# A change to a kernel

A Trainium2 kernel in Tile for eight cores. Each change is traced through the code before it is run; then its result is given, and at the end why.

## The inputs

From the reference program:

~~~python
kernel_name = 'mk_adaln_d1_jaxref_r8_4c51af'
~~~

The reference program's inputs, by name, type and shape, before any split over the cores:

~~~text
L0_attn_x: bfloat16 [1, 2048, 256]
L0_attn_in_proj_w: bfloat16 [1160, 256]
L0_attn_conv_w: bfloat16 [640, 4]
L0_attn_conv_b: bfloat16 [640]
L0_attn_dt_bias: bfloat16 [8]
L0_attn_A_log: bfloat16 [8]
L0_attn_D: bfloat16 [8]
L0_attn_norm_w: bfloat16 [512]
L0_attn_out_proj_w: bfloat16 [256, 512]
L0_ffn_router_w: bfloat16 [256, 64]
L0_ffn_router_bias: bfloat16 [64]
L0_ffn_wg: bfloat16 [64, 256, 64]
L0_ffn_wu: bfloat16 [64, 256, 64]
L0_ffn_wd: bfloat16 [64, 64, 256]
L0_ffn_swg: bfloat16 [2, 256, 256]
L0_ffn_swu: bfloat16 [2, 256, 256]
L0_ffn_swd: bfloat16 [2, 256, 256]
L0_c: bfloat16 [1, 256]
L0_wmod: bfloat16 [256, 1536]
~~~

## The kernel

This version passes the check below.

~~~python
import contextlib
import numpy as np
import ml_dtypes
import concourse.bass as bass
from concourse import mybir
from concourse.libnrt import PhysicalAddress
from concourse.replica_groups import get_dma_mask_from_physical, logical_to_physical_core_id
BF = mybir.dt.bfloat16
F32 = mybir.dt.float32
ACT = mybir.ActivationFunctionType
ALU = mybir.AluOpType
NC8 = 8
ALL = [list(range(NC8))]
def input_shard_spec():
    return {}
def _tables():
    i = np.arange(128)
    ident = np.eye(128, dtype=np.float32)
    U = (i[:, None] > i[None, :]).astype(np.float32)
    V = (i[:, None] <= i[None, :]).astype(np.float32)
    one = np.ones((128, 128), np.float32)
    dup = ident[:, 64:128]
    nhi = i % 16
    dm = (np.arange(16)[None, :] == nhi[:, None]).astype(np.float32)
    cb = np.concatenate([ident, dup, U, V, one, V, dm], axis=1).astype(ml_dtypes.bfloat16)
    core = np.zeros((NC8, 128, 130), np.float32)
    jj = i // 16
    for r in range(NC8):
        core[r, :, 0] = float(r > 0)
        core[r, :, 1] = (jj < r)
        for k in range(NC8):
            core[r, k, 2:130] = ((jj < k) & (k < r))
    return cb, core
def kernel(tc, ins, outs):
    nc = tc.nc
    cb_np, core_np = _tables()
    cb_d = nc.inline_tensor(cb_np, name="k_cb")
    core_d = nc.inline_tensor(core_np, name="k_core")
    out = outs[0]
    x_d = ins["L0_attn_x"]
    pools = []
    def mkpool(**kw):
        p = tc.tile_pool(**kw)
        pools.append(p)
        return p.__enter__()
    cst = mkpool(name="cst", bufs=1)
    wk = mkpool(name="wk", bufs=1)
    act_pool = mkpool(name="actp", bufs=14)
    sg_pool = mkpool(name="sgp", bufs=3)
    ps = mkpool(name="ps", bufs=6, space=bass.MemoryType.PSUM)
    pa = mkpool(name="pa", bufs=1, space=bass.MemoryType.PSUM)
    dr = mkpool(name="dr", bufs=1, space=bass.MemoryType.DRAM)
    def psum(shape, dt=F32):
        return ps.tile(shape, dt, tag="b", name="psb")
    V = nc.vector
    S = nc.scalar
    G = nc.gpsimd
    T = nc.tensor
    def mm(o, l, r, start, stop):
        return T.matmul(o, l, r, start=start, stop=stop)
    SY = nc.sync
    BID = mybir.EngineType
    stack = contextlib.ExitStack()
    stack.enter_context(tc.manual_schedule(engines={BID.PE, BID.DVE, BID.Activation, BID.SP, BID.Pool}))
    S.preload_act_table_set("natural_log_exp_and_others")
    cT = cst.tile([128, 2], BF, name="cT")
    S.dma_start(cT[:], ins["L0_c"][0, :].rearrange("(k p) -> p k", p=128))
    cw = cst.tile([128, 5, 4], BF, name="cw")
    S.dma_start(cw[:], ins["L0_attn_conv_w"][:, :].rearrange("(t p) k -> p t k", p=128))
    cbA = cst.tile([128, 192], BF, name="cbA")
    S.dma_start(cbA[:], cb_d[:, 0:192])
    ident = cbA[:, 0:128]
    identx = cbA[:, 0:192]
    wmod = cst.tile([128, 2, 1536], BF, name="wmod")
    wm_v = ins["L0_wmod"][:, :].rearrange("(k p) m -> p k m", p=128)
    win = cst.tile([128, 9, 256], BF, name="win")
    ipw = ins["L0_attn_in_proj_w"]
    pid = SY.partition_id()
    xt = wk.tile([128, 2, 256], BF, name="xt")
    SY.dma_start(xt[:], x_d[0, bass.ds(pid * 256, 256), :].rearrange("(t p) d -> p t d", p=128))
    xh = wk.tile([4, 256], BF, name="xh")
    SY.dma_start(xh[:], x_d[0, bass.ds((pid * 256 + 2044) % 2048, 4), :])
    SY.dma_start(win[:, 4:9, :], ipw[512:1152, :].rearrange("(t p) d -> p t d", p=128))
    wdtr = cst.tile([8, 256], BF, name="wdtr")
    SY.dma_start(wdtr[:], ipw[1152:1160, :])
    cbB = cst.tile([128, 528], BF, name="cbB")
    SY.dma_start(win[:, 0:4, :], ipw[0:512, :].rearrange("(t p) d -> p t d", p=128))
    SY.dma_start(cbB[:], cb_d[:, 192:720])
    Ub = cbB[:, 0:128]
    Vb = cbB[:, 128:256]
    dm = cbB[:, 512:528]
    onesb = cbB[:, 256:384]
    core = cst.tile([128, 130], F32, name="core")
    SY.dma_start(core[:], core_d[bass.ds(pid, 1), :, :].rearrange("a p c -> p (a c)"))
    flag = core[:, 0:1]
    valid = core[:, 1:2]
    sel = core[0:8, 2:130]
    SY.dma_start(wmod[:, :, 512:1536], wm_v[:, :, 512:1536])
    wor = cst.tile([128, 2, 512], BF, name="wor")
    SY.dma_start(wor[:], ins["L0_attn_out_proj_w"][:, :].rearrange("(t p) e -> p t e", p=128))
    rw = cst.tile([128, 2, 64], BF, name="rw")
    SY.dma_start(rw[:], ins["L0_ffn_router_w"][:, :].rearrange("(p k) e -> p k e", k=2))
    swg = cst.tile([128, 2, 2, 256], BF, name="swg")
    SY.dma_start(swg[:], ins["L0_ffn_swg"][:, :, :].rearrange("s (p k) h -> p s k h", k=2))
    swu = cst.tile([128, 2, 2, 256], BF, name="swu")
    SY.dma_start(swu[:], ins["L0_ffn_swu"][:, :, :].rearrange("s (p k) h -> p s k h", k=2))
    hv = cst.tile([128, 3, 8], BF, name="hv")
    G.dma_start(hv[:, 1, :], ins["L0_attn_A_log"][:].partition_broadcast(128))
    cbr = cst.tile([1, 640], BF, name="cbr")
    G.dma_start(cbr[:], ins["L0_attn_conv_b"][:].unsqueeze(0))
    G.dma_start(hv[:, 0, :], ins["L0_attn_dt_bias"][:].partition_broadcast(128))
    G.dma_start(wmod[:, :, 0:512], wm_v[:, :, 0:512])
    NCH = 8
    EC = 64 // NCH
    wgs, wus, wds = [], [], []
    for c in range(NCH):
        wgs.append(cst.tile([128, EC, 2, 64], BF, name=f"wg{c}"))
        wus.append(cst.tile([128, EC, 2, 64], BF, name=f"wu{c}"))
        wds.append(cst.tile([128, EC // 2, 256], BF, name=f"wd{c}"))
    def load_gu0(c):
        es = slice(c * EC, (c + 1) * EC)
        return [SY.dma_start(wgs[c][:], ins["L0_ffn_wg"][es, :, :].rearrange("e (p k) f -> p e k f", k=2))]
    def load_gu1(c):
        es = slice(c * EC, (c + 1) * EC)
        return [SY.dma_start(wus[c][:], ins["L0_ffn_wu"][es, :, :].rearrange("e (p k) f -> p e k f", k=2))]
    def load_gu(c):
        return load_gu0(c) + load_gu1(c)
    def load_d(c):
        es = slice(c * EC, (c + 1) * EC)
        return [SY.dma_start(wds[c][:], ins["L0_ffn_wd"][es, :, :].rearrange("(i a) f d -> (a f) i d", a=2))]
    acc = [pa.tile([128, 512], F32, name=f"acc{t}") for t in range(2)]
    warm = cst.tile([128, 512], BF, name="warm")
    V.memset(warm[:], 0.0)
    onesr_t = cst.tile([1, 128], BF, name="onesr_t")
    V.memset(onesr_t[:], 1.0)
    onesr = onesr_t[:]
    epsb = cst.tile([128, 2], F32, name="epsb")
    V.memset(epsb[:, 0:1], 1e-5)
    V.memset(epsb[:, 1:2], 1e-6)
    lw = wk.tile([128, 8, 112], BF, name="lw")
    V.memset(lw[:], 0.0)
    lw1 = wk.tile([128, 8, 112], BF, name="lw1")
    V.memset(lw1[:], 0.0)
    def dummy(n, cols=512):
        for _ in range(n):
            mm(acc[1][:, 0:cols], warm[:, 0:128], warm[:, 0:cols], True, True)
    def gated(d, name):
        tc.add_manual_dep(d.ins, name, mybir.DependencyInfo(mybir.DependencyClass.Sync, mybir.DependencyReason.DATA), reason="order")
    recvA = wk.tile([8, 8], F32, name="recvA")
    colA = tc.collective(replica_groups=ALL, shared_outs=[recvA[:]], sems=1)
    ccA = colA.__enter__()
    dummy(9)
    csl = cst.tile([128, 4, 2], F32, name="csl")
    S.activation(csl[:, 0, :], cT[:], ACT.Exp, scale=-1.0)
    V.tensor_scalar_add(csl[:, 1, :], csl[:, 0, :], 1.0)
    V.reciprocal(csl[:, 2, :], csl[:, 1, :])
    cs = cst.tile([128, 2], BF, name="cs")
    V.tensor_mul(cs[:], csl[:, 2, :], cT[:])
    csb = cst.tile([128, 2, 128], BF, name="csb")
    md = cst.tile([128, 12], F32, name="md")
    mdp = cst.tile([128, 4], F32, name="mdp")
    def modmm(m, mps):
        sec = m // 2
        for k in range(2):
            if sec in (3, 4):
                l = wmod[:, k, sec * 256 + (m % 2):(sec + 1) * 256:2]
            else:
                l = wmod[:, k, m * 128:(m + 1) * 128]
            mm(mps[:, m:m + 1], l, cs[:, k:k + 1], k == 0, k == 1)
    dg = cst.tile([128, 4, 4, 128], BF, name="dg")
    dgx = cst.tile([128, 4, 192], BF, name="dgx")
    cwf = cst.tile([128, 5, 4], F32, name="cwf")
    def mkdg(eng, ft, k):
        o, i = (dg[:, ft, k, :], ident) if ft < 4 else (dgx[:, k, :], identx)
        if eng is S:
            S.mul(o, i, cwf[:, ft, k:k + 1])
        else:
            eng.tensor_scalar_mul(o, i, cwf[:, ft, k:k + 1])
    V.tensor_copy(cwf[:], cw[:])
    for k in range(4):
        mkdg(V, 0, k)
    for k in range(4):
        mkdg(S, 1, k)
    for ft in (2, 3):
        for k in range(4):
            mkdg(G, ft, k)
    G.dma_start(hv[:, 2, :], ins["L0_attn_D"][:].partition_broadcast(128))
    nwT = cst.tile([128, 4], BF, name="nwT")
    G.dma_start(nwT[:], ins["L0_attn_norm_w"][:].rearrange("(t p) -> p t", p=128))
    rb = cst.tile([128, 64], BF, name="rb")
    G.dma_start(rb[:], ins["L0_ffn_router_bias"][:].partition_broadcast(128))
    G.tensor_copy(csb[:], cs[:].unsqueeze(2).to_broadcast([128, 2, 128]))
    An = cst.tile([128, 8], F32, name="An")
    S.activation(An[:], hv[:, 1, :], ACT.Exp)
    z = wk.tile([128, 2, 256], BF, name="z")
    zh = wk.tile([4, 256], BF, name="zh")
    st1 = wk.tile([128, 3, 6], F32, name="st1")
    ag1 = wk.tile([128, 3, 4], F32, name="ag1")
    winT = cst.tile([128, 2, 1160], BF, name="winT")
    wtp = [psum([128, 640], BF) for _ in range(2)]
    dummy(1)
    for kd in (1, 0):
        p = wtp[kd]
        for j, t in enumerate(range(4, 9)):
            T.transpose(p[:, j * 128:(j + 1) * 128], win[:, t, kd * 128:(kd + 1) * 128], ident)
    dummy(1)
    wdp = psum([128, 2, 8], BF)
    for kd in range(2):
        T.transpose(wdp[:, kd, :], wdtr[:, kd * 128:(kd + 1) * 128], ident[0:8, 0:8])
    V.bn_stats(st1[:, 0, :], xt[:, 0, :])
    V.bn_stats(st1[:, 1, :], xt[:, 1, :])
    V.bn_aggr(ag1[:, 0, 0:2], st1[:, 0, :])
    V.bn_aggr(ag1[:, 1, 0:2], st1[:, 1, :])
    V.bn_stats(st1[0:4, 2, :], xh[:])
    V.bn_aggr(ag1[0:4, 2, 0:2], st1[0:4, 2, :])
    S.activation(ag1[:, 0:2, 2], ag1[:, 0:2, 1], ACT.Ln, bias=epsb[:, 0:1])
    S.activation(ag1[:, 0:2, 3], ag1[:, 0:2, 2], ACT.Exp, scale=-0.5)
    S.activation(ag1[0:4, 2, 2:3], ag1[0:4, 2, 1:2], ACT.Ln, bias=epsb[0:4, 0:1])
    S.activation(ag1[0:4, 2, 3:4], ag1[0:4, 2, 2:3], ACT.Exp, scale=-0.5)
    V.tensor_copy(winT[:, 1, 512:1152], wtp[1][:])
    for t in range(2):
        V.tensor_scalar(z[:, t, :], xt[:, t, :], ag1[:, t, 0:1], ag1[:, t, 3:4], ALU.subtract, ALU.mult)
    V.tensor_scalar(zh[:], xh[:], ag1[0:4, 2, 0:1], ag1[0:4, 2, 3:4], ALU.subtract, ALU.mult)
    S.copy(winT[:, 0, 512:1152], wtp[0][:])
    hT = wk.tile([128, 2, 260], BF, name="hT")
    mps = psum([128, 12])
    for m in range(4):
        modmm(m, mps)
    dummy(1)
    hp_ = [psum([128, 260], BF) for _ in range(2)]
    for t in range(2):
        for kd in range(2):
            T.transpose(hp_[kd][:, 4 + t * 128:4 + (t + 1) * 128], z[:, t, kd * 128:(kd + 1) * 128], ident)
    for kd in range(2):
        T.transpose(hp_[kd][:, 0:4], zh[:, kd * 128:(kd + 1) * 128], ident[0:4, 0:4])
    gate_p = []
    def gateT(kd):
        p = psum([128, 512], BF)
        for t in range(4):
            T.transpose(p[:, t * 128:(t + 1) * 128], win[:, t, kd * 128:(kd + 1) * 128], ident)
        gate_p.append(p)
    for t in range(2):
        mm(acc[t][:], onesr, cbr[:, 0:512], True, False)
        gateT(t)
    V.tensor_scalar_add(mdp[:, 0:2], mps[:, 2:4], 1.0)
    V.tensor_copy(md[:, 0:4], mps[:, 0:4])
    V.tensor_copy(winT[:, :, 1152:1160], wdp[:])
    V.tensor_scalar(hT[:, 0, 0:260], hp_[0][:, 0:260], mdp[:, 0:1], md[:, 0:1], ALU.mult, ALU.add)
    S.activation(hT[:, 1, 0:260], hp_[1][:, 0:260], ACT.Identity, bias=md[:, 1:2], scale=mdp[:, 1:2])
    dps = psum([128, 2, 8])
    for t in range(2):
        for kd in range(2):
            mm(dps[:, t, :], hT[:, kd, 4 + t * 128:4 + (t + 1) * 128], winT[:, kd, 1152:1160], kd == 0, False)
        mm(dps[:, t, :], onesr, hv[0:1, 0, :], False, True)
    ub = wk.tile([128, 5, 260], BF, name="ub")
    up = {}
    def umm(ft):
        p = psum([128, 260])
        for kd in range(2):
            mm(p[:, 0:259], winT[:, kd, 512 + ft * 128:512 + (ft + 1) * 128], hT[:, kd, 1:260], kd == 0, kd == 1)
        up[ft] = p
    def uev(ft, eng):
        (S.copy if eng is S else V.tensor_copy)(ub[:, ft, 0:259], up[ft][:, 0:259])
    for ft in range(5):
        umm(ft)
    dtw = wk.tile([128, 6, 2, 8], F32, name="dtw")
    aH = wk.tile([128, 2, 8], BF, name="aH")
    S.activation(dtw[:, 1], dps[:], ACT.Abs)
    S.activation(dtw[:, 2], dtw[:, 1], ACT.Exp, scale=-1.0)
    S.activation(dtw[:, 3], dtw[:, 2], ACT.Ln, bias=1.0)
    for k in range(4):
        mkdg(V, 4, k)
    V.tensor_copy(winT[:, 0, 0:512], gate_p[0][:])
    V.tensor_copy(winT[:, 1, 0:512], gate_p[1][:])
    V.scalar_tensor_tensor(dtw[:, 4], dps[:], 0.0, dtw[:, 3], ALU.max, ALU.add)
    V.scalar_tensor_tensor(aH[:, 1::-1, :], dtw[:, 4], -1.0, An[:].unsqueeze(1).to_broadcast([128, 2, 8]), ALU.mult, ALU.mult)
    dt = dtw[:, 4]
    abf = aH[:, 1::-1, :]
    uev(0, S)
    uev(1, S)
    uev(2, S)
    uev(3, V)
    uev(4, V)
    def convx(t, fts):
        for ft in fts:
            for k in range(4):
                mm(acc[t][:, ft * 128:(ft + 1) * 128], ub[:, ft, t * 128 + k:t * 128 + k + 128], dg[:, ft, k, :], False, k == 3 and ft == 3)
    xs = wk.tile([128, 2, 512], BF, name="xs")
    xd = wk.tile([128, 2, 512], BF, name="xd")
    Bs = wk.tile([128, 2, 64], BF, name="Bs")
    eps_ = psum([128, 42])
    aHf = aH[:].rearrange("p a h -> p (a h)")
    mm(eps_[:, 0:16], Ub, aHf[:, 0:16], True, False)
    mm(eps_[:, 16:24], Ub, aHf[:, 8:16], False, False)
    mm(eps_[:, 8:16], onesb, aHf[:, 0:8], False, False)
    mm(eps_[:, 32:40], onesb, aHf[:, 0:8], False, False)
    mm(eps_[:, 24:32], onesb, aHf[:, 8:16], False, False)
    mm(eps_[:, 32:40], onesb, aHf[:, 8:16], False, False)
    for hh in range(2):
        mm(eps_[hh * 64:(hh + 1) * 64, 40:41], cbr[0:1, 576:640], onesr[:, 0:1], False, True)
    wE = wk.tile([128, 4, 8], F32, name="wE")
    wgt = wk.tile([128, 3, 8], F32, name="wgt")
    atot = wk.tile([1, 8], F32, name="atot")
    S.activation(wE[:], eps_[:, 0:32].rearrange("p (a h) -> p a h", a=4), ACT.Exp)
    S.copy(atot[:], eps_[0:1, 32:40])
    S.preload_act_table_set("silu_and_others")
    (sA,) = ccA.sems
    iA = ccA.remote_dma_broadcast_einops(recvA[:], atot[:], remote_sem=sA, repeat="R p c -> S (R p) c")
    ccA.wait_inc(sA, iA, acquire=[recvA[:]])
    colA.__exit__(None, None, None)
    V.tensor_scalar_mul(ub[:, :, 0:3], ub[:, :, 0:3], flag)
    wgi = V.tensor_mul(wgt[:, 1::-1, :], wE[:, 0:2], dt[:, ::-1, :])
    aU = wk.tile([128, 2, 8, 128], BF, name="aU")
    def mkaU(E, t):
        E.tensor_mul(aU[:, t], Ub.unsqueeze(1).to_broadcast([128, 8, 128]), abf[:, t, :].unsqueeze(2).to_broadcast([128, 8, 128]))
    mkaU(G, 0)
    convx(1, (0, 1, 2, 3))
    pB = psum([128, 2, 64])
    for t in range(2):
        for k in range(4):
            mm(pB[:, t, :], ub[:, 4, t * 128 + k:t * 128 + k + 128], dgx[:, k, 0:64], k == 0, False)
        mm(pB[:, t, :], onesr, cbr[:, 512:576], False, True)
    convx(0, (0, 1, 2, 3))
    def silux(t, hf):
        c = slice(hf * 256, hf * 256 + 256)
        S.activation(xs[:, t, c], acc[t][:, c], ACT.Silu)
    def mkxd(t, hf):
        c = slice(hf * 256, hf * 256 + 256)
        V.tensor_mul(xd[:, t, c].rearrange("p (h q) -> p h q", h=4), xs[:, t, c].rearrange("p (h q) -> p h q", h=4),
                     wgt[:, t, hf * 4:hf * 4 + 4].unsqueeze(2).to_broadcast([128, 4, 64]))
    cbC = cst.tile([128, 1], F32, name="cbC")
    V.tensor_copy(cbC[:], eps_[:, 40:41])
    V.tensor_mul(wgt[:, 2, :], wE[:, 2, :], dt[:, 0, :])
    dmv = cst.tile([128, 16], BF, name="dmv")
    V.tensor_scalar_mul(dmv[:], dm, valid)
    mkaU(V, 1)
    silux(1, 0)
    silux(1, 1)
    mkxd(1, 0)
    mkxd(1, 1)
    pC = psum([128, 256])
    for k in range(4):
        mm(pC[:], dgx[:, k, 64:192], ub[:, 4, k:k + 256], k == 0, k == 3)
    sg = wk.tile([128, 4, 256], BF, name="sg")
    sg_p = []
    for i2 in range(2):
        p = psum([128, 2, 256])
        for i in range(2):
            ft = i2 * 2 + i
            for kd in range(2):
                mm(p[:, i, :], winT[:, kd, ft * 128:(ft + 1) * 128], hT[:, kd, 4:260], kd == 0, kd == 1)
        sg_p.append(p)
    S.activation(Bs[:], pB[:], ACT.Silu)
    silux(0, 0)
    silux(0, 1)
    mkxd(0, 0)
    mkxd(0, 1)
    CT = wk.tile([128, 256], BF, name="CT")
    BT = wk.tile([64, 256], BF, name="BT")
    S.activation(CT[:], pC[:], ACT.Silu, bias=cbC[:, 0:1])
    for i2 in range(2):
        S.activation(sg[:, i2 * 2:i2 * 2 + 2, :], sg_p[i2][:], ACT.Silu)
    S.preload_act_table_set("natural_log_exp_and_others")
    sp = [psum([64, 256]) for _ in range(2)]
    for hf in range(2):
        c = slice(hf * 256, hf * 256 + 256)
        for t in (1, 0):
            mm(sp[hf][:], Bs[:, t, :], xd[:, t, c], t == 1, t == 0)
    mps2 = psum([128, 12])
    for m in range(4, 10):
        modmm(m, mps2)
    xdt = wk.tile([128, 2, 512], BF, name="xdt")
    xD = wk.tile([128, 2, 512], BF, name="xD")
    def mkx(o, t, w):
        G.tensor_mul(o[:, t, :].rearrange("p (h q) -> p h q", h=8), xs[:, t, :].rearrange("p (h q) -> p h q", h=8),
                     w.unsqueeze(2).to_broadcast([128, 8, 64]))
    mkx(xdt, 1, dt[:, 1, :])
    mkx(xD, 1, hv[:, 2, :])
    recvS = wk.tile([128, 4, 512], BF, name="recvS")
    colS = tc.collective(replica_groups=ALL, shared_outs=[recvS[:]], sems=1)
    ccS = colS.__enter__()
    mkx(xdt, 0, dt[:, 0, :])
    pBT = psum([64, 256], BF)
    for t in range(2):
        T.transpose(pBT[:, t * 128:(t + 1) * 128], Bs[:, t, :], ident)
    st_sb = wk.tile([64, 512], BF, name="st_sb")
    for hf in range(2):
        ev = V.tensor_copy(st_sb[:, hf * 256:hf * 256 + 256], sp[hf][:])
    (sS,) = ccS.sems
    iS = ccS.remote_dma_broadcast_einops(recvS[:], st_sb[:], remote_sem=sS, repeat="R (b a) c -> S (R a) b c", sizes={"a": 16})
    ccS.wait_inc(sS, iS, acquire=[recvS[:]])
    colS.__exit__(None, None, None)
    swd = cst.tile([128, 4, 256], BF, name="swd")
    stream = []
    def push(ds, after=None):
        for d in ds:
            if len(stream) >= 3:
                gated(d, stream[-3].ins.name)
            if after is not None:
                gated(d, after.ins.name)
                after = None
            stream.append(d)
    push(load_gu(0), wgi)
    push([SY.dma_start(swd[:], ins["L0_ffn_swd"][:, :, :].rearrange("s (q p) d -> p (s q) d", p=128))])
    push(load_d(0))
    push(load_gu(1), ev)
    for c in range(2, NCH - 1):
        push(load_gu(c))
        if c > 2:
            push(load_d(c - 2))
    V.tensor_copy(md[:, 4:10], mps2[:, 4:10])
    V.tensor_copy(BT[:], pBT[:])
    V.tensor_scalar_add(mdp[:, 2:4], md[:, 8:10], 1.0)
    ga = cst.tile([128, 3, 2], F32, name="ga")
    g_ = md[:, 4:6]
    V.tensor_scalar(ga[:, 0, :], g_, 0.0, 0.5, ALU.is_ge, ALU.subtract)
    V.scalar_tensor_tensor(ga[:, 1, :], g_, -1.0, g_, ALU.mult, ALU.max)
    V.tensor_scalar(ga[:, 1, :], ga[:, 1, :], 0.25, 2.0, ALU.max, ALU.mult)
    mkx(xD, 0, hv[:, 2, :])
    xdp = wk.tile([128, 1, 512], BF, name="xdp")
    mkx(xdp, 0, wgt[:, 2, :])
    wps = psum([128, 8])
    mm(wps[:], sel, recvA[:], True, True)
    wx = wk.tile([128, 8], F32, name="wx")
    S.activation(wx[:], wps[:], ACT.Exp)
    L0 = wk.tile([128, 8, 128], BF, name="L0")
    L1 = wk.tile([128, 8, 128], BF, name="L1")
    M0 = wk.tile([128, 8, 128], BF, name="M0")
    M1 = wk.tile([128, 8, 128], BF, name="M1")
    sdo = wk.tile([128, 4, 256], BF, name="sdo")
    Cp = wk.tile([128, 4, 256], BF, name="Cp")
    for i2 in range(2):
        p = psum([128, 2, 256])
        for j in range(2):
            h = (i2 * 2 + j) * 2
            for t in range(2):
                for hh in range(2):
                    mm(p[hh * 64:(hh + 1) * 64, j, t * 128:(t + 1) * 128], abf[:, t, h + hh:h + hh + 1].to_broadcast([128, 64]), Vb, True, True)
        S.activation(sdo[:, i2 * 2:i2 * 2 + 2, :], p[:], ACT.Exp)
    nwf = cst.tile([128, 4], F32, name="nwf")
    G.tensor_copy(nwf[:], nwT[:])
    gp = psum([128, 2, 128])
    for t in range(2):
        for a in range(2):
            mm(gp[a * 64:(a + 1) * 64, t, :], BT[:, t * 128 + a * 64:t * 128 + (a + 1) * 64], CT[0:64, t * 128:(t + 1) * 128], True, True)
    Gm = wk.tile([128, 2, 128], BF, name="Gm")
    V.tensor_mul(ga[:, 2, :], ga[:, 0, :], ga[:, 1, :])
    V.tensor_mul(Gm[:], gp[:], Vb.unsqueeze(1).to_broadcast([128, 2, 128]))
    dga = cst.tile([128, 2, 128], BF, name="dga")
    for kh in range(2):
        V.tensor_scalar_mul(dga[:, kh, :], ident, ga[:, 2, kh:kh + 1])
    wx1 = wk.tile([128, 8], F32, name="wx1")
    V.tensor_mul(wx1[:], wx[:], wE[:, 3, :])
    V.tensor_mul(lw[:, :, 48:64], dmv[:].unsqueeze(1).to_broadcast([128, 8, 16]), wx[:].unsqueeze(2).to_broadcast([128, 8, 16]))
    V.tensor_mul(lw1[:, :, 48:64], dmv[:].unsqueeze(1).to_broadcast([128, 8, 16]), wx1[:].unsqueeze(2).to_broadcast([128, 8, 16]))
    for t in range(2):
        ts_ = slice(t * 128, (t + 1) * 128)
        G.tensor_mul(Cp[:, :, ts_], sdo[:, :, ts_], CT[:, ts_].unsqueeze(1).to_broadcast([128, 4, 128]))
    def mkM(t, hq):
        c = slice(hq * 4, hq * 4 + 4)
        V.tensor_mul((M0, M1)[t][:, c], (L0, L1)[t][:, c], Gm[:, t, :].unsqueeze(1).to_broadcast([128, 4, 128]))
    for t in range(2):
        for hq in range(2):
            p = psum([128, 4, 128])
            for j in range(4):
                for a in range(2):
                    mm(p[a * 64:(a + 1) * 64, j, :], aU[:, t, hq * 4 + j, a * 64:(a + 1) * 64], Vb, True, True)
            S.activation((L0, L1)[t][:, hq * 4:hq * 4 + 4, :], p[:], ACT.Exp)
            mkM(t, hq)
    gath = wk.tile([128, 2, 8, 256], BF, name="gath")
    for r in range(8):
        G.memset(gath[:, :, r, :], 0.0)
    yps = [psum([128, 4, 128]) for _ in range(2)]
    sin_p = psum([128, 4, 64])
    sin = wk.tile([128, 4, 64], BF, name="sin")
    yf = wk.tile([128, 2, 4, 128], BF, name="yf")
    ysq = wk.tile([128, 2, 4, 128], BF, name="ysq")
    woT = cst.tile([128, 4, 256], BF, name="woT")
    for t in range(2):
        for i in range(4):
            for a in range(2):
                mm(yps[t][a * 64:(a + 1) * 64, i, :], xD[:, t, i * 128 + a * 64:i * 128 + (a + 1) * 64], ident, i == 0, False)
    wop = []
    for e2 in range(2):
        p = acc[e2][:].rearrange("p (j c) -> p j c", j=2)
        for j in range(2):
            for kh in range(2):
                for a in range(2):
                    mm(p[a * 64:(a + 1) * 64, j, kh * 128:(kh + 1) * 128], wor[:, kh, (e2 * 2 + j) * 128 + a * 64:(e2 * 2 + j) * 128 + (a + 1) * 64], dga[:, kh, :], j == 0 and kh == 0, j == 1 and kh == 1)
        wop.append(p)
    def wev(e2, j):
        S.mul(woT[:, e2 * 2 + j, :], wop[e2][:, j, :], nwf[:, e2 * 2 + j:e2 * 2 + j + 1])
    wev(0, 0)
    wev(0, 1)
    wev(1, 0)
    def states(o, w, first):
        for i in range(4):
            for b in range(4):
                for hh in range(2):
                    h = 2 * i + hh
                    mm(o[hh * 64:hh * 64 + 64, i, :], w[:, h, 48 - b * 16:112 - b * 16], recvS[:, b, h * 64:(h + 1) * 64], first and b == 0, b == 3 and (first or i == 3))
    states(sin_p, lw, True)
    V.tensor_copy(sin[:], sin_p[:])
    sin1_p = psum([128, 4, 64])
    sin1 = wk.tile([128, 4, 64], BF, name="sin1")
    def ydiag(t, s_, m_):
        for i in range(4):
            for hh in range(2):
                h = i * 2 + hh
                mm(yps[t][hh * 64:(hh + 1) * 64, i, :], xdt[:, s_, h * 64:(h + 1) * 64], m_(h), False, False)
    def yoff(t):
        for i in range(4):
            for hh in range(2):
                q = slice(hh * 64, (hh + 1) * 64)
                mm(yps[t][q, i, :], (sin[q, i, :], sin1[q, i, :])[t], Cp[q, i, t * 128:(t + 1) * 128], False, i == 3)
    z2 = wk.tile([128, 2, 256], BF, name="z2")
    rr = wk.tile([128, 2, 2], F32, name="rr")
    onec = onesb[:, 0:1]
    h2T = wk.tile([128, 2, 256], BF, name="h2T")
    st2 = wk.tile([128, 2, 6], F32, name="st2")
    ag2 = wk.tile([128, 2, 4], F32, name="ag2")
    x1 = wk.tile([128, 2, 256], F32, name="x1")
    gb = cst.tile([128, 4, 256], F32, name="gb")
    def vsum(t):
        for i in range(4):
            for a in range(2):
                q = slice(a * 64, (a + 1) * 64)
                mm(acc[t][q, 320:321], ysq[:, t, i, q], onec, i == 0, i == 3)
    def oproj(t, r=range(4)):
        for i in r:
            for a in range(2):
                q = slice(a * 64, (a + 1) * 64)
                mm(op[t][q, :], yf[:, t, i, q], woT[:, i, :], i == 0, i == 3)
    def rstd(t):
        S.activation(rr[:, 0, t:t + 1], acc[t][:, 320:321], ACT.Ln, bias=epsb[:, 1:2], scale=1.0 / 512)
        S.activation(rr[:, 1, t:t + 1], rr[:, 0, t:t + 1], ACT.Exp, scale=-0.5)
    def res(t):
        V.scalar_tensor_tensor(x1[:, t, :], op[t][:], rr[:, 1, t:t + 1], xt[:, t, :], ALU.mult, ALU.add)
        V.bn_stats(st2[:, t, :], x1[:, t, :])
        V.bn_aggr(ag2[:, t, 0:2], st2[:, t, :])
    def rstd2(t):
        S.activation(ag2[:, t, 2:3], ag2[:, t, 1:2], ACT.Ln, bias=epsb[:, 0:1])
        S.activation(ag2[:, t, 3:4], ag2[:, t, 2:3], ACT.Exp, scale=-0.5)
    def mkz(t):
        V.tensor_scalar(z2[:, t, :], x1[:, t, :], ag2[:, t, 0:1], ag2[:, t, 3:4], ALU.subtract, ALU.mult)
    def trz(t):
        for k in range(2):
            if t == 0:
                T.transpose(h2p[t][k], z2[:, t, k::2], ident)
            else:
                for a in range(2):
                    mm(h2p[t][k][a * 64:(a + 1) * 64], z2[:, t, k + 128 * a:128 * (a + 1):2], ident, True, True)
    def evz(t):
        c = slice(t * 128, (t + 1) * 128)
        V.tensor_scalar(h2T[:, 0, c], h2p[t][0], mdp[:, 2:3], md[:, 6:7], ALU.mult, ALU.add)
        if t == 0:
            V.bn_aggr(ag2[:, 1, 0:2], st2[:, 1, :])
        S.activation(h2T[:, 1, c], h2p[t][1], ACT.Identity, bias=md[:, 7:8], scale=mdp[:, 3:4])
    def logits(t):
        for k in range(2):
            for a in range(2):
                q = slice(a * 64, (a + 1) * 64)
                mm(lps[t][q, :], h2T[:, k, t * 128 + a * 64:t * 128 + (a + 1) * 64], rw[:, k, :], k == 0, k == 1)
    def expl(t):
        V.reduce_max(sm[t][:, 9:10], lps[t], axis=mybir.AxisListType.X, negate=True)
        S.activation(lb[t][:, 1, :], lps[t], ACT.Exp, bias=sm[t][:, 9:10])
        V.tensor_add(lb[t][:, 0, :], lps[t], rb[:])
    def idle(n):
        for _ in range(n):
            mm(acc[1][:, 0:256], warm[:, 0:128], warm[:, 0:256], True, True)
    ydiag(0, 0, lambda h: M0[:, h, :])
    for hh in range(2):
        mm(sin1_p[hh * 64:(hh + 1) * 64, :, :], Bs[:, 0, :], xdp[:, 0, :].rearrange("p (i a q) -> p a i q", i=4, a=2)[:, hh], True, False)
    states(sin1_p, lw1, False)
    S.copy(sin1[:], sin1_p[:])
    wev(1, 1)
    yoff(0)
    ydiag(1, 1, lambda h: M1[:, h, :])
    V.tensor_mul(yf[:, 0], yps[0][:], sg[:, :, 0:128])
    V.tensor_mul(ysq[:, 0], yf[:, 0], yf[:, 0])
    yoff(1)
    op = [psum([128, 256]) for _ in range(2)]
    oproj(0, range(3))
    vsum(0)
    oproj(0, range(3, 4))
    V.tensor_mul(yf[:, 1], yps[1][:], sg[:, :, 128:256])
    rstd(0)
    S.activation(ysq[:, 1], yf[:, 1], ACT.Square)
    oproj(1)
    vsum(1)
    rstd(1)
    h2a = [psum([128, 128], BF) for _ in range(2)]
    lps = [psum([128, 64])[:], acc[1][:, 256:320]]
    h2p = [[h2a[0][:], h2a[1][:]], [acc[0][:, 384:512], acc[1][:, 384:512]]]
    lb = [wk.tile([128, 4, 64], F32, name=f"lb{t}") for t in range(2)]
    sm = [wk.tile([128, 16], F32, name=f"sm{t}") for t in range(2)]
    cm = [wk.tile([128, 64], BF, name=f"cm{t}") for t in range(2)]
    for k in range(2):
        mm(acc[0][:, 0:256], csb[:, k, :], wmod[:, k, 1280:1536], k == 0, k == 1)
    res(0)
    V.scalar_tensor_tensor(x1[:, 1, :], op[1][:], rr[:, 1, 1:2], xt[:, 1, :], ALU.mult, ALU.add)
    rstd2(0)
    S.activation(gb[:, 1, :], acc[0][:, 0:256], ACT.Abs)
    S.copy(gb[:, 3, :], acc[0][:, 0:256])
    G.tensor_scalar(gb[:, 0, :], gb[:, 3, :], 0.0, 0.5, ALU.is_ge, ALU.subtract)
    G.tensor_scalar(gb[:, 1, :], gb[:, 1, :], 0.25, 2.0, ALU.max, ALU.mult)
    gbh = cst.tile([128, 256], BF, name="gbh")
    G.tensor_mul(gbh[:], gb[:, 0, :], gb[:, 1, :])
    def pre(E, w, sl=slice(0, 4)):
        n = sl.stop - sl.start
        E.tensor_mul(w[:, sl], w[:, sl], gbh[:].unsqueeze(1).to_broadcast([128, n, 256]))
    pre(G, swd)
    mkz(0)
    V.bn_stats(st2[:, 1, :], x1[:, 1, :])
    idle(7)
    trz(0)
    idle(1)
    evz(0)
    rstd2(1)
    mkz(1)
    logits(0)
    combT = wk.tile([64, 256], BF, name="combT")
    comb_d = dr.tile([64, 256], BF, name="comb_d")
    cbts = [wk.tile([128, 8, 256], BF, name=f"cbt{c}") for c in range(4)]
    NG = 18
    LAG = 10
    acts = {}
    pgu = {}
    def gu_mm(g, ts=(0, 256), parts=(0, 1)):
        if g not in pgu:
            if g == 3:
                pgu[g] = tuple(acc[t][:].rearrange("p (m c) -> p m c", m=2) for t in range(2))
            else:
                pgu[g] = (psum([128, 2, 256]), psum([128, 2, 256]))
        pg, pu = pgu[g]
        c_ = slice(*ts)
        for (pp, sw, ws) in [((pg, swg, wgs), (pu, swu, wus))[i] for i in parts]:
            for m in range(2):
                for k in range(2):
                    for a in range(2):
                        if g < 2:
                            l = sw[:, g, k, m * 128 + a * 64:m * 128 + (a + 1) * 64]
                        else:
                            c, r = divmod((g - 2) * 2 + m, EC // 2)
                            l = ws[c][:, 2 * r + a, k, :]
                        mm(pp[a * 64:(a + 1) * 64, m, c_], l, h2T[:, k, c_], k == 0, k == 1)
    def gu_ew(g):
        pg, pu = pgu.pop(g)
        sgt = sg_pool.tile([128, 2, 256], BF, name="sgt")
        S.activation(sgt[:], pg[:], ACT.Silu)
        at = act_pool.tile([128, 2, 256], BF, name="at")
        V.tensor_mul(at[:], sgt[:], pu[:])
        acts[g] = at
    def scale(g):
        if g >= 2:
            at = acts[g]
            a2 = act_pool.tile([128, 2, 256], BF, name="a2", tag="a2", bufs=14)
            c, r = divmod((g - 2) * 2, 8)
            V.tensor_mul(a2[:], at[:], cbts[c][:, r:r + 2, :])
            acts[g] = a2
    def down(g, ts):
        at = acts[g]
        for t in ts:
            for m in range(2):
                if g < 2:
                    r = swd[:, g * 2 + m, :]
                else:
                    i = (g - 2) * 2 + m
                    c, q = divmod(i, EC // 2)
                    r = wds[c][:, q, :]
                for a in range(2):
                    mm(acc[t][a * 64:(a + 1) * 64, 0:256], at[:, m, t * 128 + a * 64:t * 128 + (a + 1) * 64], r, g == 0 and m == 0, g == NG - 1 and m == 1)
    expl(0)
    gu_mm(0, (0, 128))
    gu_mm(1, (0, 128), (0,))
    trz(1)
    evz(1)
    gu_mm(1, (0, 128), (1,))
    gu_mm(2, (0, 128), (0,))
    logits(1)
    gu_mm(2, (0, 128), (1,))
    for g in range(3):
        gu_mm(g, (128, 256))
    expl(1)
    S.preload_act_table_set("silu_and_others")
    def top(t):
        V.max(sm[t][:, 0:8], lb[t][:, 0, :])
    def combine(t):
        V.scalar_tensor_tensor(lb[t][:, 2, :], lb[t][:, 0, :], sm[t][:, 3:4], lb[t][:, 1, :], ALU.is_ge, ALU.mult, accum_out=sm[t][:, 10:11])
        V.reciprocal(sm[t][:, 11:12], sm[t][:, 10:11])
        V.tensor_scalar_mul(cm[t][:], lb[t][:, 2, :], sm[t][:, 11:12])
    for t in range(2):
        top(t)
    for t in range(2):
        combine(t)
    gu_mm(3)
    gu_ew(0)
    gu_ew(1)
    cps = psum([64, 256], BF)
    for t in range(2):
        T.transpose(cps[:, t * 128:(t + 1) * 128], cm[t][:], ident)
    V.tensor_copy(combT[:], cps[:])
    G.dma_start(comb_d[:], combT[:])
    cv = comb_d[:, :].rearrange("(i a) t -> a i t", a=2)
    gu_ew(2)
    gu_ew(3)
    for c in range(4):
        for a in range(2):
            cb_i = G.dma_start(cbts[c][a * 64:(a + 1) * 64, :, :], cv[a, c * 8:(c + 1) * 8, :].unsqueeze(0).to_broadcast([64, 8, 256]))
        if c == 0:
            push(load_gu(NCH - 1), cb_i)
            for c_ in range(NCH - 3, NCH):
                push(load_d(c_))
        if c == 2:
            pre(G, wds[3])
    for c in range(4, 6):
        pre(G, wds[c])
    for b in range(2, NG // 2):
        g0 = 2 * b
        gu_mm(g0)
        gu_mm(g0 + 1)
        dn = [g for g in (g0 - LAG, g0 - LAG + 1) if g >= 0]
        if b >= 6:
            for g in {6: (2, 3, 4, 5), 7: (6, 7, 8, 9), 8: (12, 13)}[b]:
                scale(g)
        gu_ew(g0)
        gu_ew(g0 + 1)
        if b < 5:
            pre(V, wds[b - 2])
        if b == 7:
            scale(10)
            scale(11)
        for g in dn:
            down(g, (0, 1))
    rest = range(NG - LAG, NG)
    for c in (6, 7):
        for a in range(2):
            scale(2 * c + 2 + a)
            pre(V, wds[c], slice(2 * a, 2 * a + 2))
    o2 = [wk.tile([128, 256], BF, name=f"o2_{t}") for t in range(2)]
    ov = out[0, :, :].rearrange("(r t p) d -> p t r d", r=8, p=128)
    def fin(t):
        V.tensor_add(o2[t][:], acc[t][:, 0:256], x1[:, t, :])
    for g in rest[:-2]:
        down(g, (0,))
    for g in rest[:2]:
        down(g, (1,))
    for g in rest[-2:]:
        down(g, (0,))
    fin(0)
    for g in rest[2:]:
        down(g, (1,))
    fin(1)
    with tc.collective(replica_groups=ALL, shared_outs=[gath[:]], sems=2) as c2:
        for t in range(2):
            s2 = c2.sems[t]
            for arm in tc.SwitchCoreId([mybir.EngineType.Pool], n=128):
                r = arm.logical % 8
                base = arm.logical - r
                if r == 0:
                    tot = 0
                    for q in range(1, 8):
                        sp_ = logical_to_physical_core_id(base + q, 0)
                        tot += bin(get_dma_mask_from_physical(sp_, arm.pa.phys)).count("1")
                    if t == 0:
                        c2.wait_entry_barrier(synchronizes=[gath[:]])
                    c2.wait_inc(s2, tot, acquire=[gath[:, t]])
                else:
                    dphys = logical_to_physical_core_id(base, 0)
                    dpa = PhysicalAddress.from_phys(dphys)
                    mask = get_dma_mask_from_physical(arm.pa.phys, dphys)
                    c2.remote_dma(gath[:, t, r, :], o2[t][:], remote_sem=s2,
                                  pid=dpa.pnc, routing_id=dpa.rid, dma_engine_mask=mask)
    for t in range(2):
        nc.sync.dma_start(ov[:, t, 0], o2[t][:])
        nc.sync.dma_start(ov[:, t, 1:8], gath[:, t, 1:8])
    stack.close()
    for p in reversed(pools):
        p.__exit__(None, None, None)
~~~

## The check

Each version is built for the chip and then run in the instruction-level simulator with its race detector on. The run must end, and the outputs must be finite and agree with the reference within bounds. A version can fail by a data race, a semaphore race, a deadlock, NaN or inf, wrong values, a read of memory that it has not written, or a refusal by the build. The simulator fills memory that was never written with NaN and refuses most reads of bytes that still belong to an earlier tile. Tile gives a tile its slot at its first write; tiles of one tag take their slots in the order in which the code first writes them, while other ready work may be reordered; a deadlock over slots is found when the kernel is built. The race detector takes semaphore waits and drains, with what follows from them, as order. Queue order serves between TensorE's matmuls and transposes, except in the row-tile case below; on another engine it does not order a compute instruction's write after an earlier compute instruction's read, whatever the distance. It also counts as data races, when nothing orders them, two engines on one PSUM bank and 32-partition quadrant, reads included; two matmuls from different row tiles of one tiling mode into one bank and quadrant; and two Pool instructions in which different Q7 cores both read or both write the same 16 partitions, the cores being counted from each operand's start partition. A wait on an engine's compute instruction covers its earlier compute instructions. Most reads of SBUF or PSUM bytes last written under another tensor's name are refused, padding included.

## Change 1, to the kernel above

~~~diff
--- before.py
+++ after.py
@@ -226,7 +226,7 @@
     mps = psum([128, 12])
     for m in range(4):
         modmm(m, mps)
-    dummy(1)
+    mm(acc[1][:], onesr, cbr[:, 0:512], True, False)
     hp_ = [psum([128, 260], BF) for _ in range(2)]
     for t in range(2):
         for kd in range(2):
@@ -239,8 +239,8 @@
         for t in range(4):
             T.transpose(p[:, t * 128:(t + 1) * 128], win[:, t, kd * 128:(kd + 1) * 128], ident)
         gate_p.append(p)
-    for t in range(2):
-        mm(acc[t][:], onesr, cbr[:, 0:512], True, False)
+    mm(acc[0][:], onesr, cbr[:, 0:512], True, False)
+    for t in range(2):
         gateT(t)
     V.tensor_scalar_add(mdp[:, 0:2], mps[:, 2:4], 1.0)
     V.tensor_copy(md[:, 0:4], mps[:, 0:4])
@@ -564,7 +564,6 @@
     def expl(t):
         V.reduce_max(sm[t][:, 9:10], lps[t], axis=mybir.AxisListType.X, negate=True)
         S.activation(lb[t][:, 1, :], lps[t], ACT.Exp, bias=sm[t][:, 9:10])
-        V.tensor_add(lb[t][:, 0, :], lps[t], rb[:])
     def idle(n):
         for _ in range(n):
             mm(acc[1][:, 0:256], warm[:, 0:128], warm[:, 0:256], True, True)
@@ -677,13 +676,14 @@
     evz(1)
     gu_mm(1, (0, 128), (1,))
     gu_mm(2, (0, 128), (0,))
+    gu_mm(2, (0, 128), (1,))
     logits(1)
-    gu_mm(2, (0, 128), (1,))
     for g in range(3):
         gu_mm(g, (128, 256))
     expl(1)
     S.preload_act_table_set("silu_and_others")
     def top(t):
+        V.tensor_add(lb[t][:, 0, :], lps[t], rb[:])
         V.max(sm[t][:, 0:8], lb[t][:, 0, :])
     def combine(t):
         V.scalar_tensor_tensor(lb[t][:, 2, :], lb[t][:, 0, :], sm[t][:, 3:4], lb[t][:, 1, :], ALU.is_ge, ALU.mult, accum_out=sm[t][:, 10:11])
~~~

### Trace

1. The hunks, in order.
 - Hunk 1: `dummy(1)` after `modmm` becomes `mm(acc[1][:], onesr, cbr[:, 0:512], True, False)`. It touches bank acc[1], `onesr`, `cbr`.
 - Hunk 2: the seed of acc[0] stands alone and `gateT(0)`, `gateT(1)` follow. It touches acc[0] and two psum slots of tag "b".
 - Hunk 3: `V.tensor_add(lb[t][:, 0, :], lps[t], rb[:])` leaves `expl`.
 - Hunk 4: `gu_mm(2, (0, 128), (1,))` now precedes `logits(1)`, and the add reappears as the first line of `top(t)`. It touches tag "b", `lps`, acc[1] columns 256:320, `lb`, `rb`.

2. Hunk 1: does anything overwrite the early seed of acc[1]? The `dummy` calls are `dummy(9)`, two of `dummy(1)` before the transposes of `win` and `wdtr`, and the replaced one. All remaining ones precede the new line. The next `True` start in acc[1] is the `wop` product for e2 = 1, after `convx(1, ...)` has added and `silux(1, ...)` has read. The seed spans 512 columns and 128 partitions, so `convx(1)` with start False adds onto set bits. Seed intact.

3. Operands of that line: `cbr` is written by `G.dma_start(cbr[:], ...)` and `onesr_t` by `V.memset`, both earlier in the code and under those names, so Tile places the waits. K is 1 at partition 0, while the preceding `dummy` in that bank uses all 128 rows. Both start at row 0, so they are not two different row tiles of one mode. Matmuls complete in program order by the Trainium skill's TensorE page, so the later seed lands last.

4. Hunk 2: `gateT` writes bf16 [128, 512] tiles in the same order as before, gate 0 then gate 1; acc[0] is a separate pool. `convx(0)` still meets its seed. Nothing changes in the slot order of tag "b".

5. Hunks 3 and 4, values: `top(t)` adds before `V.max`, and `combine(t)` follows both `top` calls, so `lb[t][:, 0, :]` is written before its readers. For t = 1 the add reads acc[1][:, 256:320]; `gu_mm(3)`, which starts over acc[1], comes after both `top` calls. Numbers would be right.

6. Lifetimes: `lps[0]` is `psum([128, 64])[:]`, a tag "b" tile, and `ps` has `bufs=6`. Previously its last reader was in `expl(0)`, ahead of `gu_mm(0, (0, 128))`. Now the last reader is the add in `top(0)`, written after `expl(1)`. Can the pool carry it that long?

7. Slots by hand, at first write. `op[0]`, `op[1]` are last read by `res(0)` and the `scalar_tensor_tensor` into x1[:, 1]; `h2a[0]`, `h2a[1]` by `evz(0)`. All four can go by then, and `lps[0]` holds 1.
 - `gu_mm(0, (0, 128))`: pg0, pu0, total 3.
 - `gu_mm(1, (0, 128), (0,))`: pg1, total 4.
 - `trz(1)` writes acc[0] and acc[1], no slot.
 - `gu_mm(1, (0, 128), (1,))`: pu1, total 5.
 - `gu_mm(2, (0, 128), (0,))`: pg2, total 6.
 - `gu_mm(2, (0, 128), (1,))`: pu2 needs a seventh.

8. Which of the six can be given back? The gu pairs are read first by `gu_ew(0)`, `gu_ew(1)`, `gu_ew(2)`, all later than `top`, and they also need `gu_mm(g, (128, 256))`, later on TensorE. Only `lps[0]` could free, through `top(0)`'s add on VectorE.

9. Can VectorE reach that add? `manual_schedule` names PE, DVE, Activation, SP and Pool, so each takes the written order. Before the add stands `V.reduce_max(sm[1][:, 9:10], lps[1], ...)` of `expl(1)`. It reads what `logits(1)` writes, and `logits(1)` now stands behind the blocked `gu_mm(2, (0, 128), (1,))` on TensorE. The cycle: pu2 waits for `lps[0]`'s release, the release for the add, the add for `reduce_max(1)`, that for `logits(1)`, that for pu2's first write.

10. Would the old order of `logits(1)` and the last part of `gu_mm(2)` matter? With `logits(1)` first, VectorE could run `expl(1)` and the add and free the slot. The swap is what closes the loop; `acc` has separate banks, 2 beside 6, so no eighth-bank spare exists.

11. Weighing: the early seed and the moved add are sound in value and order. The slot cycle is met on any schedule keeping the written order, and would be found when the kernel is built. Forecast: the build reports a deadlock over the slots of tag "b" at pu2's first write.

Verdict before the run: it deadlocks (chance of passing: 4 in 100).

### Result

The version deadlocked.

~~~text
concourse.bass_interp.DeadlockException: Deadlock detected!
Tile psb_917 (needed by I-926, InstMatmult from kernel.py::60) is waiting for a slot of tag 'b' of pool 'ps' (bufs=6); all of that tag's slots are held by psb_822, psb_874, psb_875, psb_892, psb_893, psb_916.
If the tiles on a line above must be live at the same time, raise bufs= for their tag or give some of them another tag.
Core 0, ins I-927, InstMatmult from kernel.py::60 deadlocked waiting for instruction I-926, InstMatmult from kernel.py::60 to start in instruction I-927
Core 0, ins I-928, InstMatmult from kernel.py::60 deadlocked waiting for instruction I-926, InstMatmult from kernel.py::60 to start in instruction I-928
~~~

## Trying a fix

Steps 7 to 10 found this fault: `psb_917` is pu2, stopped at I-926, and the six named holders are `lps[0]` and the five gu tiles. The repair must put `logits(1)` ahead of pu2's first write; only that swapped line is at fault.

~~~diff
--- before.py
+++ after.py
@@ -677,6 +677,6 @@
     gu_mm(1, (0, 128), (1,))
     gu_mm(2, (0, 128), (0,))
+    logits(1)
     gu_mm(2, (0, 128), (1,))
-    logits(1)
     for g in range(3):
         gu_mm(g, (128, 256))
~~~

TensorE writes `lps[1]` in acc[1] before waiting for pu2's slot, so VectorE can run `reduce_max` of `expl(1)` and the add of `top(0)`, which frees `lps[0]`. The risk is that this release stands after pu2's first write in the code; `umm(3)` already waits likewise for the later copies of `gate_p`. Six tiles stay live, `gu_mm(3)` uses acc, and `cps` follows `gu_ew(0)`. The early seed seems sound. Chance of passing: 92 in 100.

The patched version passed the check.

The run confirms that `logits(1)` ahead of pu2's first write breaks the cycle; it was not run on a chip. The patch cures the fault and gives up the swap; pu2 still waits for the add of `top(0)`. "only that swapped line is at fault" is too strong: the cycle also needs the moved add, and keeping the add for t = 0 in `expl(0)` would be another place to mend. The early seed was not tested alone.

## Why change 1 failed

The message shows a first write that waits while all slots of its tag are held by live tiles. A tile holds its slot until its last use, a read or a write, has run. A cycle arises when the last use of every holder depends on that first write or on work queued behind it. In the passing kernel the add stood in `expl(0)`, before `expl(1)` on VectorE, so freeing `lps[0]` did not depend on `logits(1)`.

On a chip. The build stops while the instructions are being ordered, so no program exists and nothing reaches a chip.

The trace in hindsight. The forecast was right. Step 9 decided it, and step 7's count of six, with the seventh refused, agrees with the message.

Step 9's claim that `manual_schedule` makes each engine take the written order rested on the call's name, since its code is not printed; the deadlock and the pass both fit it. Step 10's remark that `logits(1)` placed first would free the slot is borne out by the patched version, which runs that order with the moved add. The early acc[1] seed of steps 2 and 3 stays in the patched version, which passed, so the check accepts it there.

To carry over. When a change moves the last use of a pooled tile later, or moves a first write of its tag ahead of other work, count the tag's live tiles at each first write before that last use. Where the slots are all taken, follow everything that the holders' last uses wait for, on their own engines and on others, and see whether it leads back to the first write that needs the slot.
